# A change to a kernel

A Trainium2 kernel in Tile for eight cores. Each change is traced through the code before it is run; then its result is given, and at the end why.

## The inputs

From the reference program:

~~~python
kernel_name = 'mk_perceiver_d1_seqx_r4_de3200'
~~~

The reference program's inputs, by name, type and shape, before any split over the cores:

~~~text
x: bfloat16 [128, 32, 256]
ctx_1024: bfloat16 [128, 257, 256]
L0_xattn_Wq: bfloat16 [256, 256]
L0_xattn_bq: bfloat16 [256]
L0_xattn_Wk: bfloat16 [256, 256]
L0_xattn_bk: bfloat16 [256]
L0_xattn_Wv: bfloat16 [256, 256]
L0_xattn_bv: bfloat16 [256]
L0_xattn_Wo: bfloat16 [256, 256]
L0_xattn_bo: bfloat16 [256]
L0_attn_q_w: bfloat16 [256, 256]
L0_attn_q_b: bfloat16 [256]
L0_attn_k_w: bfloat16 [256, 256]
L0_attn_k_b: bfloat16 [256]
L0_attn_v_w: bfloat16 [256, 256]
L0_attn_v_b: bfloat16 [256]
L0_attn_o_w: bfloat16 [256, 256]
L0_attn_o_b: bfloat16 [256]
L0_attn_qn_scale: bfloat16 [256]
L0_attn_kn_scale: bfloat16 [256]
L0_ffn_gate_w: bfloat16 [256, 8]
L0_ffn_gate_b: bfloat16 [8]
L0_ffn_w1: bfloat16 [8, 256, 1024]
L0_ffn_b1: bfloat16 [8, 1024]
L0_ffn_w2: bfloat16 [8, 1024, 256]
L0_ffn_b2: bfloat16 [8, 256]
~~~

## The kernel

This version passes the check below.

~~~python
import ml_dtypes
import numpy as np
import concourse.bass as bass
from concourse import mybir
dt = mybir.dt
AF = mybir.ActivationFunctionType
ALU = mybir.AluOpType
AX = mybir.AxisListType
ET = mybir.EngineType
F32, BF, F16 = dt.float32, dt.bfloat16, dt.float16
NCORE = 8
NB = 16
NG = 4
D = 256
H = 16
SL = 64
CAP = 160
SAFE = 140.0
SHIFT = 60.0
def input_shard_spec():
    return {}
class _Pack:
    def __init__(self):
        self.cols, self.at, self.n = [], {}, 0
    def add(self, name, arr):
        a = np.zeros((128, arr.shape[1]), np.float32)
        a[: arr.shape[0]] = arr
        self.at[name] = (self.n, arr.shape[0], arr.shape[1])
        self.cols.append(a)
        self.n += a.shape[1]
    def array(self):
        return np.ascontiguousarray(np.concatenate(self.cols, 1))
def _constants():
    p = np.arange(128)
    k = _Pack()
    k.add("ident", np.eye(128, dtype=np.float32))
    inv = 1.0 / 10000.0 ** (np.arange(0, 16, 2, dtype=np.float32) / np.float32(16))
    fr = np.arange(32, dtype=np.float32)[:, None] * inv.astype(np.float32)[None, :]
    emb = np.concatenate([fr, fr], -1).astype(np.float32)
    cos = np.cos(emb).astype(np.float32).T[p % 16]
    sin = np.sin(emb).astype(np.float32).T[p % 16]
    k.add("cos4", cos * 0.25)
    k.add("sin4", sin * 0.25)
    k.add("cos", cos)
    k.add("sin", sin)
    k.add("par", np.stack([(p // 16) % 2 == 0, (p // 16) % 2 == 1], 1).astype(np.float32))
    k.add("maskh", (p[:, None] // 16 == np.arange(8)[None]).astype(np.float32))
    r64 = np.arange(64)
    hh = (r64 // 32) * 8 + r64 % 8
    bb = (r64 // 8) % 4
    k.add("vmask", (hh[:, None] == np.arange(16)[None]).astype(np.float32))
    k.add("pmask", (bb[:, None] == (p[None] // 32)).astype(np.float32))
    k.add("iota8", np.broadcast_to(np.arange(8, dtype=np.float32)[None], (128, 8)))
    h = _Pack()
    h.add("identb", np.eye(128, dtype=np.float32))
    h.add("ltf", (p[:, None] < p[None]).astype(np.float32))
    h.add("ltb", ((p[:, None] < p[None]) & (p[:, None] // 32 == p[None] // 32)).astype(np.float32))
    h.add("bsel", (np.arange(64)[None] % 16 == 4 * (np.arange(64)[None] // 16) + p[:, None] // 32).astype(np.float32))
    rot = np.zeros((128, 128), np.float32)
    ev = np.arange(0, 128, 2)
    rot[ev + 1, ev] = -1.0
    rot[ev, ev + 1] = 1.0
    h.add("rot", rot)
    j = np.arange(16)
    tok = np.arange(512)
    h.add("tl", (j[:, None] < (tok // 32)[None]).astype(np.float32))
    h.add("eq", (j[:, None] == (tok // 32)[None]).astype(np.float32))
    h.add("esel", (p[:, None] == (tok // 64)[None]).astype(np.float32))
    return k, h
def kernel(tc, ins, outs):
    nc = tc.nc
    out = outs[0]
    K, KH = _constants()
    ctab = nc.inline_tensor(K.array(), name="ctab")
    htab = nc.inline_tensor(KH.array().astype(ml_dtypes.bfloat16), name="htab")
    itab = nc.inline_tensor(np.ascontiguousarray(np.broadcast_to(np.arange(512, dtype=np.float16)[None], (128, 512))), name="itab")
    rm = np.zeros((8, 16, 8), np.float32)
    for r in range(8):
        rm[r, :, :r] = 1.0
    rtab = nc.inline_tensor(rm, name="rtab")
    from contextlib import ExitStack
    with ExitStack() as st:
        cst = st.enter_context(tc.tile_pool(name="cst", bufs=1))
        wk = st.enter_context(tc.tile_pool(name="wk", bufs=2))
        pp = st.enter_context(tc.tile_pool(name="pp", bufs=1, space=bass.MemoryType.PSUM))
        sbank = pp.tile([128, 2, 256], F32, tag="s", bufs=1, name="sbank")
        snext = [0]
        class _View:
            def __init__(self, ap):
                self.ap = ap
            def __getitem__(self, k):
                return self.ap[k]
        def ps(dtype=F32, shape=(128, 512), tag="x"):
            if tag != "s":
                return pp.tile(list(shape), dtype, tag=tag, bufs=1 if tag == "o" else 2, name="ps" + tag)
            snext[0] ^= 1
            n = 1
            for d in shape[1:]:
                n *= d
            ap = sbank[0:shape[0], snext[0]]
            if dtype != F32:
                ap = ap.bitcast(dtype)
            ap = ap[:, 0:n]
            if len(shape) > 2:
                names = "abcd"[:len(shape) - 1]
                ap = ap.rearrange("p (%s) -> p %s" % (" ".join(names), " ".join(names)), **{m: d for m, d in zip(names, shape[1:])})
            return _View(ap)
        sc = pp.tile([128, 4, 2, 256], F32, tag="sc", bufs=1, name="sc")
        half = [0]
        def next_half():
            half[0] ^= 1
            return half[0]
        pid = nc.sync.partition_id()
        ct_all = cst.tile([128, K.n], F32, name="ct_all")
        ch_all = cst.tile([128, KH.n], BF, name="ch_all")
        iota = cst.tile([128, 512], F16, name="iota")
        def C(name):
            o, rows, n = K.at[name]
            return ct_all[0:rows, o:o + n]
        def CH(name):
            o, rows, n = KH.at[name]
            return ch_all[0:rows, o:o + n]
        wnat = {}
        names = ["L0_xattn_Wq", "L0_xattn_Wk", "L0_xattn_Wv", "L0_xattn_Wo", "L0_attn_q_w", "L0_attn_k_w", "L0_attn_v_w", "L0_attn_o_w"]
        def load_w(nm, eng):
            t = cst.tile([128, 2, D], BF, tag="nat", bufs=5, name="nat")
            eng.dma_start(t[:], ins[nm][:, :].rearrange("(t p) c -> p t c", p=128))
            wnat[nm] = t
        xin = cst.tile([128, NG, D], BF, name="xin")
        xv = ins["x"][:, :, :].rearrange("(g jj r) q d -> r jj q g d", r=8, jj=4)
        for jj in range(4):
            nc.sync.dma_start(xin[32 * jj:32 * jj + 32], xv[bass.ds(pid, 1), jj].rearrange("o q g d -> (o q) g d"))
        nc.scalar.dma_start(ch_all[:], htab[:, :])
        nc.scalar.dma_start(ct_all[:], ctab[:, :])
        for nm in names[:3]:
            load_w(nm, nc.scalar)
        vrow = cst.tile([16, D], BF, name="vrow")
        nc.gpsimd.memset(vrow[:], 0.0)
        vn = ["L0_xattn_bq", "L0_xattn_bk", "L0_xattn_bv", "L0_attn_q_b", "L0_attn_k_b", "L0_attn_qn_scale", "L0_attn_kn_scale"]
        for i, nm in enumerate(vn):
            nc.gpsimd.dma_start(vrow[i:i + 1], ins[nm][:].rearrange("(o d) -> o d", o=1))
        cv = ins["ctx_1024"][:, :, :].rearrange("(j r) k d -> r j k d", r=8)
        ctx = cst.tile([128, NB, 512], BF, name="ctx")
        ctail = cst.tile([16, D], BF, name="ctail")
        def load_ctx(j0, n):
            for j in range(j0, j0 + n):
                nc.sync.dma_start(ctx[:, j], cv[bass.ds(pid, 1), j, 0:256, :].rearrange("o (p t) d -> p (o t d)", t=2))
        load_ctx(0, 2)
        nc.sync.dma_start(ctail[:], cv[bass.ds(pid, 1), :, 256, :].rearrange("o j d -> (o j) d"))
        load_ctx(2, 4)
        for nm in names[3:]:
            load_w(nm, nc.sync)
        load_ctx(6, 10)
        bc = cst.tile([128, 3, D], BF, name="bc")
        for i, nm in enumerate(["L0_xattn_bo", "L0_attn_v_b", "L0_attn_o_b"]):
            nc.gpsimd.dma_start(bc[:, i], ins[nm][:].rearrange("(o d) -> o d", o=1).broadcast_to([128, D]))
        gbc = cst.tile([128, 8], BF, name="gbc")
        nc.sync.dma_start(gbc[:], ins["L0_ffn_gate_b"][:].rearrange("(o d) -> o d", o=1).broadcast_to([128, 8]))
        gw_b = cst.tile([128, 2, 8], BF, name="gw_b")
        nc.sync.dma_start(gw_b[:], ins["L0_ffn_gate_w"][:, :].rearrange("(t p) e -> p t e", p=128))
        rmask = cst.tile([16, 8], F32, name="rmask")
        nc.sync.dma_start(rmask[:], rtab[bass.ds(pid, 1)].rearrange("o j r -> (o j) r"))
        b1p = cst.tile([128, 1024], BF, name="b1p")
        b2p = cst.tile([128, D], BF, name="b2p")
        nc.gpsimd.memset(b1p[:], 0.0)
        nc.gpsimd.memset(b2p[:], 0.0)
        nc.sync.dma_start(b1p[0:8], ins["L0_ffn_b1"][:, :])
        nc.sync.dma_start(b2p[0:8], ins["L0_ffn_b2"][:, :])
        nc.sync.dma_start(iota[:], itab[:, :])
        we = [None] * 8
        def load_expert(e, pool, tag):
            bufs = 6 if tag == "P" else 1
            t1 = pool.tile([128, 2, 1024], BF, tag=tag if tag == "P" else tag + "a", bufs=bufs, name="w1")
            nc.sync.dma_start(t1[:], ins["L0_ffn_w1"][e].rearrange("(t p) f -> p t f", p=128))
            t2 = pool.tile([128, 8, 256], BF, tag=tag if tag == "P" else tag + "b", bufs=bufs, name="w2")
            nc.sync.dma_start(t2[:], ins["L0_ffn_w2"][e].rearrange("(t p) d -> p t d", p=128))
            we[e] = (t1, t2)
        for e in range(5):
            load_expert(e, cst, "we%d" % e)
        nc.scalar.preload_act_table_set("natural_log_exp_and_others")
        ident = C("ident")
        identb = CH("identb")
        epsb = cst.tile([128, 3], F32, name="epsb")
        nc.vector.memset(epsb[:, 2:3], -SHIFT)
        nc.vector.memset(epsb[:, 0:1], 1e-5)
        nc.vector.memset(epsb[:, 1:2], 1e-13)
        ltfb, ltbb, bselb, eselb = CH("ltf"), CH("ltb"), CH("bsel"), CH("esel")
        onesb = cst.tile([128, 128], BF, name="onesb")
        nc.gpsimd.memset(onesb[:], 1.0)
        vf = cst.tile([128, 16, 2], F32, name="vf")
        vecT = cst.tile([128, 2, 16], BF, name="vecT")
        p = ps(BF, (128, 2, 16), "s")
        for ct in range(2):
            nc.tensor.transpose(p[:, ct, :], vrow[:, ct * 128:(ct + 1) * 128], identb[0:16, 0:16])
        nc.vector.tensor_copy(vecT[:], p[:])
        nc.vector.tensor_copy(vf[:].rearrange("p i c -> p c i"), p[:])
        p = ps(F32, (128, 2, 2), "s")
        for ct in range(2):
            nc.tensor.matmul(p[:, ct, :], lhsT=CH("rot"), rhs=vecT[:, ct, 3:5], start=True, stop=True)
        nc.vector.tensor_copy(vf[:, 8:10].rearrange("p i c -> p c i"), p[:])
        gwf = cst.tile([128, 2, 8], F32, name="gwf")
        nc.vector.tensor_copy(gwf[:], gw_b[:])
        def wT_ps(nm):
            p = ps(BF, (128, 2, 256))
            for ct in range(2):
                for ot in range(2):
                    nc.tensor.transpose(p[:, ct, ot * 128:(ot + 1) * 128], wnat[nm][:, ot, ct * 128:(ct + 1) * 128], identb)
            return p
        wT = {}
        def plain_wT(nm):
            t = cst.tile([128, 2, 256], BF, name="T_" + nm)
            nc.vector.tensor_copy(t[:], wT_ps(nm)[:])
            wT[nm] = t
        for nm in names[:3]:
            plain_wT(nm)
        def rsqrt_act(dst, src, bias, scale=1.0):
            nc.scalar.activation(dst, src, AF.Ln, bias=bias, scale=scale)
            nc.scalar.activation(dst, dst, AF.Exp, scale=-0.5)
        def mean_var(src, tag):
            s6 = wk.tile([128, 6], F32, tag="s6" + tag, name="s6")
            mv = wk.tile([128, 2], F32, tag="mv" + tag, name="mv")
            nc.vector.bn_stats(s6[:], src)
            nc.vector.bn_aggr(mv[:], s6[:])
            return mv
        def pair_T(src, tag, pt="s"):
            p = ps(F32, (128, 2, 128), pt)
            for ct in range(2):
                nc.tensor.transpose(p[:, ct, :], src[:, ct * 128:(ct + 1) * 128], ident)
            hi = wk.tile([128, 2, 128], F16, tag="hi" + tag, name="hi")
            lo = wk.tile([128, 2, 128], F16, tag="lo" + tag, name="lo")
            nc.scalar.copy(hi[:], p[:])
            nc.vector.tensor_sub(lo[:], p[:], hi[:])
            return hi, lo
        def make_q(g):
            mv = mean_var(xin[:, g], "l1")
            rs = wk.tile([128, 1], F32, tag="rs", name="rs")
            rsqrt_act(rs[:], mv[:, 1:2], epsb[:, 0:1])
            xn = wk.tile([128, D], F32, tag="xn", bufs=1, name="xn")
            nc.vector.tensor_scalar(xn[:], xin[:, g], mv[:, 0:1], rs[:], op0=ALU.subtract, op1=ALU.mult)
            hi, lo = pair_T(xn, "x")
            yield
            p = ps(F32, (128, 2, 128), "s")
            w = wT["L0_xattn_Wq"]
            for hg in range(2):
                n = 0
                for src in (hi, lo):
                    for kt in range(2):
                        nc.tensor.matmul(p[:, hg, :], lhsT=w[:, kt, hg * 128:(hg + 1) * 128], rhs=src[:, kt, :], start=n == 0, stop=n == 3)
                        n += 1
            q32 = wk.tile([128, 2, 128], F32, tag="q32", bufs=1, name="q32")
            for hg in range(2):
                nc.scalar.activation(q32[:, hg], p[:, hg], AF.Identity, bias=vf[:, 0, hg:hg + 1])
            qh = cst.tile([128, 2, 4, 2, 32], F16, name="qh%d" % g)
            ql = cst.tile([128, 2, 4, 2, 32], F16, name="ql%d" % g)
            q4 = q32[:].rearrange("p h (b q) -> p (h b) q", b=4)
            for par in range(2):
                m = C("par")[:, par:par + 1]
                oh = qh[:].rearrange("p h b r q -> p (h b) r q")[:, :, par]
                ol = ql[:].rearrange("p h b r q -> p (h b) r q")[:, :, par]
                nc.vector.tensor_scalar(oh, q4, m, None, op0=ALU.mult)
                nc.vector.scalar_tensor_tensor(ol, q4, m, oh, op0=ALU.mult, op1=ALU.subtract)
            qbd[g] = (qh, ql)
            qa = wk.tile([128, 2, 4, 32], F32, tag="xn", bufs=1, name="qa")
            nc.scalar.activation(qa[:].rearrange("p h b q -> p (h b q)"), q32[:].rearrange("p h q -> p (h q)"), AF.Abs)
            qm = wk.tile([128, 8], F32, tag="qm", name="qm")
            nc.vector.tensor_reduce(qm[:], qa[:].rearrange("p h b q -> p (h b) q"), axis=AX.X, op=ALU.max)
            qmh = cst.tile([128, 8, 8], F16, name="qmh%d" % g)
            nc.vector.tensor_tensor(qmh[:], qm[:].unsqueeze(2).to_broadcast([128, 8, 8]), C("maskh").unsqueeze(1).to_broadcast([128, 8, 8]), op=ALU.mult)
            qmx[g] = qmh
        qbd = [None] * NG
        qmx = [None] * NG
        nmax = cst.tile([128, NB], F32, name="nmax")
        scl = cst.tile([128, NB], F32, name="scl")
        def drain(*gens):
            gens = list(gens)
            while gens:
                for q in list(gens):
                    try:
                        next(q)
                    except StopIteration:
                        gens.remove(q)
        drain(make_q(0))
        p = ps(BF, (128, 2, 16))
        for ct in range(2):
            nc.tensor.transpose(p[:, ct, :], ctail[:, ct * 128:(ct + 1) * 128], identb[0:16, 0:16])
        ctT = cst.tile([128, 2, 16], BF, name="ctT")
        nc.vector.tensor_copy(ctT[:], p[:])
        ctR = cst.tile([128, 2, 4, 2, 4, 8], BF, name="ctR")
        for kt in range(2):
            for g in range(4):
                for a in range(2):
                    nc.gpsimd.tensor_copy(ctR[:, kt, g, a], ctT[:, kt, 4 * g:4 * g + 4].unsqueeze(2).to_broadcast([128, 4, 8]))
        p = ps(F32, (128, 2, 16))
        for hg in range(2):
            for kt in range(2):
                nc.tensor.matmul(p[:, hg, :], lhsT=wT["L0_xattn_Wk"][:, kt, hg * 128:(hg + 1) * 128], rhs=ctT[:, kt, :], start=kt == 0, stop=kt == 1)
        ktl = cst.tile([128, 2, 16], F32, name="ktl")
        for hg in range(2):
            nc.vector.tensor_scalar(ktl[:, hg], p[:, hg], vf[:, 1, hg:hg + 1], None, op0=ALU.add)
        kbd32 = cst.tile([128, 2, 16, 8], F32, name="kbd32")
        kbh = cst.tile([128, 2, 16, 8], F16, name="kbh")
        kbl = cst.tile([128, 2, 16, 8], F16, name="kbl")
        for hg in range(2):
            nc.vector.tensor_tensor(
                kbd32[:, hg], ktl[:, hg].unsqueeze(2).to_broadcast([128, 16, 8]),
                C("maskh").unsqueeze(1).to_broadcast([128, 16, 8]), op=ALU.mult)
        nc.vector.tensor_copy(kbh[:], kbd32[:])
        nc.vector.tensor_sub(kbl[:], kbd32[:], kbh[:])
        def tail(g):
            qh, ql = qbd[g]
            p = ps(F32, (64, 128))
            for hg in range(2):
                n = 0
                for kk, qq in ((kbh, qh), (kbh, ql), (kbl, qh)):
                    for par in range(2):
                        nc.tensor.matmul(p[32 * hg:32 * hg + 32, :], lhsT=kk[:, hg, 4 * g:4 * g + 4, :].rearrange("p b h -> p (b h)"),
                                         rhs=qq[:, hg, :, par, :], start=n == 0, stop=n == 5)
                        n += 1
            pm = wk.tile([64, 128], F32, tag="pm", name="pm")
            nc.vector.tensor_scalar(pm[:], p[:], SAFE, None, op0=ALU.min)
            nc.scalar.activation(pm[:], pm[:], AF.Exp, bias=epsb[0:64, 2:3])
            nc.gpsimd.tensor_tensor(pm[:], pm[:], C("pmask"), op=ALU.mult)
            p = ps(F32, (64, 256))
            for kt in range(2):
                nc.tensor.matmul(p[:], lhsT=ctR[:, kt, g].rearrange("p a b h -> p (a b h)"),
                                 rhs=wT["L0_xattn_Wv"][:, kt, :], start=kt == 0, stop=kt == 1)
            vb = wk.tile([64, 16, 17], F32, tag="vb", name="vb")
            nc.vector.tensor_tensor(vb[:, :, 0:16], p[:].rearrange("p (h d) -> p h d", h=16),
                                    C("vmask").unsqueeze(2).to_broadcast([64, 16, 16]), op=ALU.mult)
            nc.vector.tensor_copy(vb[:, :, 16:17], C("vmask").unsqueeze(2))
            return pm, vb
        NVX = 6
        vxs = []
        for i in range(NVX):
            t = cst.tile([128, 2, 16, 17], F32, tag="vx%d" % i, name="vx%d" % i)
            nc.gpsimd.memset(t[:, :, :, 16:17], 1.0)
            vxs.append(t)
        def kv(b2, res):
            cT = wk.tile([128, 2, 2, 256], BF, tag="cT", name="cT")
            p = ps(BF, (128, 2, 2, 256))
            for b in range(2):
                for ct in range(2):
                    for t in range(2):
                        nc.tensor.transpose(p[:, ct, b, t * 128:(t + 1) * 128],
                                            ctx[:, 2 * b2 + b, t * 256 + ct * 128:t * 256 + ct * 128 + 128], identb)
            nc.vector.tensor_copy(cT[:], p[:])
            yield
            kh = wk.tile([128, 2, 2, 256], F16, tag="kh", name="kh")
            kl = wk.tile([128, 2, 2, 256], F16, tag="kl", name="kl")
            for hg in range(2):
                p = ps(F32, (128, 2, 256))
                for kt in range(2):
                    nc.tensor.matmul(p[:], lhsT=wT["L0_xattn_Wk"][:, kt, hg * 128:(hg + 1) * 128], rhs=cT[:, kt], start=kt == 0, stop=kt == 1)
                nc.scalar.activation(kh[:, hg], p[:], AF.Identity, bias=vf[:, 1, hg:hg + 1])
                nc.vector.scalar_tensor_tensor(kl[:, hg], p[:], vf[:, 1, hg:hg + 1], kh[:, hg], op0=ALU.add, op1=ALU.subtract)
                yield
            def v_proj(b):
                p = ps(F32, (128, 2, 256))
                for t in range(2):
                    for kt in range(2):
                        nc.tensor.matmul(p[:, t, :], lhsT=cT[:, kt, b, t * 128:(t + 1) * 128], rhs=wT["L0_xattn_Wv"][:, kt, :], start=kt == 0, stop=kt == 1)
                vx = vxs[(2 * b2 + b) % NVX]
                src = p[:].rearrange("p t (h d) -> p (t h) d", h=16)
                dst = vx[:].rearrange("p t h e -> p (t h) e")[:, :, 0:16]
                nc.scalar.copy(dst, src)
            v_proj(0)
            yield
            ka = wk.tile([128, 2, 2, 256], F16, tag="ka", bufs=1, name="ka")
            nc.vector.tensor_scalar(ka[:].bitcast(dt.uint16), kh[:].bitcast(dt.uint16), 0x7FFF, None, op0=ALU.bitwise_and)
            p = ps(F32, (128, 2, 2, 2, 8), "x")
            qm = qmx[b2 // 2]
            for b in range(2):
                for t in range(2):
                    for hg in range(2):
                        nc.tensor.matmul(p[:, b, t, hg], lhsT=ka[:, hg, b, t * 128:(t + 1) * 128], rhs=qm[:, hg * 4 + (2 * b2 + b) % 4], start=True, stop=True)
            n0 = 2 * b2
            nc.vector.tensor_reduce(nmax[:, n0:n0 + 2], p[:].rearrange("p b t h e -> p b (t h e)"), axis=AX.X, op=ALU.max)
            nc.vector.tensor_scalar(nmax[:, n0:n0 + 2], nmax[:, n0:n0 + 2], 1.0 / SAFE, 1.0, op0=ALU.mult, op1=ALU.max)
            nc.vector.reciprocal(scl[:, n0:n0 + 2], nmax[:, n0:n0 + 2])
            yield
            v_proj(1)
            yield
            res.append((kh, kl))
        def scores(n, kh, kl):
            g, bb, b = n // 4, n % 4, n % 2
            qh, ql = qbd[g]
            hf = next_half()
            s4 = sc[:, :, hf].rearrange("p j (h t s) -> p j h t s", h=2, t=2)
            for hg in range(2):
                for t in range(2):
                    for i, (kk, qq) in enumerate(((kh, qh), (kh, ql), (kl, qh))):
                        for j in range(4):
                            s = slice(32 * j, 32 * j + 32)
                            nc.tensor.matmul(s4[:, j, hg, t, :], lhsT=kk[s, hg, b, t * 128:(t + 1) * 128],
                                             rhs=qq[s, hg, bb], start=i == 0, stop=i == 2)
            P = wk.tile([128, 4, 2, 2, 64], F32, tag="P", bufs=6, name="P")
            nc.scalar.activation(P[:].rearrange("p j h t s -> p j (h t s)"), sc[:, :, hf], AF.Exp, bias=epsb[:, 2:3], scale=scl[:, n:n + 1])
            return P
        xb = []
        x1 = [None] * NG
        x2 = cst.tile([128, NG, D], F32, name="x2")
        oh = cst.tile([128, NG, 8], F32, name="oh")
        tb = cst.tile([128, NG, D], BF, name="tb")
        lg = cst.tile([128, NG, 8], F32, name="lg")
        def proj_tok(hi, lo, nm, pt="s"):
            p = ps(F32, (128, 256), pt)
            n = 0
            for src in (hi, lo):
                for kt in range(2):
                    nc.tensor.matmul(p[:], lhsT=src[:, kt, :], rhs=wT[nm][:, kt, :], start=n == 0, stop=n == 3)
                    n += 1
            return p
        Os = {}
        def xattn_pv(g, Ps, pm, vb):
            O = pp.tile([128, 16, 17], F32, tag="o", bufs=1, name="psO")
            nc.tensor.matmul(O[:], lhsT=pm[:], rhs=vb[:], start=True, stop=False, skip_group_check=True)
            for h in range(16):
                hg, j, par = h // 8, (h % 8) // 2, h % 2
                for t in range(2):
                    for b in range(4):
                        nc.tensor.matmul(O[32 * b:32 * b + 32, h, :], lhsT=Ps[b][:, j, hg, t, 32 * par:32 * par + 32],
                                         rhs=vxs[(4 * g + b) % NVX][:, t, h, :], start=False, stop=(h == 15 and t == 1), skip_group_check=True)
            Os[g] = O
            yield
        def xattn_rest(g):
            O = Os[g]
            r = wk.tile([128, 16], F32, tag="r", name="r")
            nc.vector.reciprocal(r[:], O[:, :, 16])
            o = wk.tile([128, 256], F32, tag="o", name="o")
            nc.vector.tensor_tensor(o[:].rearrange("p (h d) -> p h d", h=16), O[:, :, 0:16], r[:].unsqueeze(2).to_broadcast([128, 16, 16]), op=ALU.mult)
            yield
            hi, lo = pair_T(o, "o", "s")
            yield
            y = proj_tok(hi, lo, "L0_xattn_Wo", "s")
            t = wk.tile([128, 256], F32, tag="x1", name="x1")
            nc.vector.tensor_tensor(t[:], y[:], xb[g][:], op=ALU.add)
            x1[g] = t
        def prep2():
            for nm in ("L0_xattn_Wo", "L0_attn_v_w", "L0_attn_o_w"):
                plain_wT(nm)
            p = ps(F32, (128, 256))
            for kt in range(2):
                nc.tensor.matmul(p[:], lhsT=vecT[:, kt, 2:3].to_broadcast([128, 128]), rhs=wT["L0_xattn_Wo"][:, kt, :], start=kt == 0, stop=kt == 1)
            bo = cst.tile([128, 256], F32, name="bo")
            nc.vector.tensor_tensor(bo[:], p[:], bc[:, 0], op=ALU.add)
            for g in range(NG):
                t = cst.tile([128, 256], F32, name="xb%d" % g)
                nc.gpsimd.tensor_tensor(t[:], xin[:, g], bo[:], op=ALU.add)
                xb.append(t)
            for i, nm in enumerate(("L0_attn_q_w", "L0_attn_k_w")):
                p = wT_ps(nm)
                f = wk.tile([128, 2, 256], F32, tag="wf", bufs=1, name="wf")
                for ct in range(2):
                    nc.vector.tensor_scalar(f[:, ct], p[:, ct], vf[:, 5 + i, ct:ct + 1], None, op0=ALU.mult)
                hl = cst.tile([128, 2, 2, 2, 256], F16, tag="whl%d" % i, name="whl%d" % i)
                nc.gpsimd.tensor_copy(hl[:, 0, 0], f[:])
                nc.gpsimd.tensor_sub(hl[:, 1, 0], f[:], hl[:, 0, 0])
                for z in range(2):
                    s = hl[:, z, 0].rearrange("p t (o two) -> p (t o) two", two=2)
                    d = hl[:, z, 1].rearrange("p t (o two) -> p (t o) two", two=2)
                    nc.gpsimd.tensor_scalar(d[:, :, 0:1], s[:, :, 1:2], -1.0, None, op0=ALU.mult)
                    nc.gpsimd.tensor_copy(d[:, :, 1:2], s[:, :, 0:1])
                wT[nm] = hl
        v4s = []
        for i in range(1):
            t = cst.tile([128, 4, 16, 17], F32, name="v4_%d" % i)
            nc.gpsimd.memset(t[:], 0.0)
            for b in range(4):
                nc.gpsimd.memset(t[32 * b:32 * b + 32, b, :, 16:17], 1.0)
            v4s.append(t)
        def self_attn(g):
            x = x1[g]
            mv = mean_var(x[:], "l2")
            rs = wk.tile([128, 2], F32, tag="rs2", name="rs2")
            rsqrt_act(rs[:, 0:1], mv[:, 1:2], epsb[:, 0:1])
            rsqrt_act(rs[:, 1:2], mv[:, 1:2], epsb[:, 1:2], scale=1.0 + 1e-8)
            ratio = wk.tile([128, 1], F32, tag="ratio", name="ratio")
            rr = wk.tile([128, 1], F32, tag="rr", name="rr")
            nc.vector.reciprocal(rr[:], rs[:, 1:2])
            nc.vector.tensor_tensor(ratio[:], rs[:, 0:1], rr[:], op=ALU.mult)
            z = wk.tile([128, 256], F32, tag="z", bufs=1, name="z")
            nc.vector.tensor_scalar(z[:], x[:], mv[:, 0:1], rs[:, 1:2], op0=ALU.subtract, op1=ALU.mult)
            yield
            hi, lo = pair_T(z, "z")
            yield
            p = proj_tok(hi, lo, "L0_attn_v_w")
            vt = wk.tile([128, 256], F32, tag="vt", bufs=1, name="vt")
            nc.vector.scalar_tensor_tensor(vt[:], p[:], ratio[:], bc[:, 1], op0=ALU.mult, op1=ALU.add)
            v4 = v4s[0]
            for b in range(4):
                s = slice(32 * b, 32 * b + 32)
                nc.gpsimd.tensor_copy(v4[s, b, :, 0:16], vt[s].rearrange("p (h d) -> p h d", h=16))
            res = []
            for i, nm in enumerate(("L0_attn_q_w", "L0_attn_k_w")):
                hl = wT[nm]
                tt = []
                for rot in range(2):
                    p = ps(F32, (128, 2, 128), "s")
                    for hg in range(2):
                        n = 0
                        for wz, src in ((0, hi), (0, lo), (1, hi)):
                            for kt in range(2):
                                nc.tensor.matmul(p[:, hg, :], lhsT=hl[:, wz, rot, kt, hg * 128:(hg + 1) * 128], rhs=src[:, kt, :], start=n == 0, stop=n == 5)
                                n += 1
                    tab = C(("cos4", "sin4", "cos", "sin")[2 * i + rot])
                    t = wk.tile([128, 2, 4, 32], F32, tag="rt%d" % rot, name="rt")
                    for hg in range(2):
                        nc.vector.scalar_tensor_tensor(
                            t[:, hg], p[:, hg].rearrange("p (b q) -> p b q", b=4),
                            vf[:, (3 + i) if rot == 0 else (8 + i), hg:hg + 1],
                            tab.unsqueeze(1).to_broadcast([128, 4, 32]), op0=ALU.add, op1=ALU.mult)
                    tt.append(t)
                    yield
                f = wk.tile([128, 2, 4, 32], F32, tag="qk%d" % i, name="qk")
                nc.gpsimd.tensor_tensor(f[:], tt[0][:], tt[1][:], op=ALU.add)
                res.append(f)
            qf, kf = res
            qb = wk.tile([128, 2, 4, 2, 32], F32, tag="qb", bufs=1, name="qb")
            for par in range(2):
                nc.scalar.mul(qb[:].rearrange("p h b r q -> p (h b) r q")[:, :, par], qf[:].rearrange("p h b q -> p (h b) q"), C("par")[:, par:par + 1])
            yield
            hf = next_half()
            for hg in range(2):
                for j in range(4):
                    s = slice(32 * j, 32 * j + 32)
                    for b in range(4):
                        nc.tensor.matmul(sc[32 * b:32 * b + 32, j, hf, hg * 64:hg * 64 + 64], lhsT=kf[s, hg, b, :], rhs=qb[s, hg, b], start=True, stop=True, skip_group_check=True)
            w = wk.tile([128, 4, 128], F32, tag="sw", bufs=1, name="sw")
            nc.vector.tensor_scalar(w[:], sc[:, :, hf, 0:128], -44.0, None, op0=ALU.max)
            nc.scalar.activation(w[:], w[:], AF.Exp, scale=-1.0)
            nc.scalar.activation(w[:], w[:], AF.Ln, bias=1.0)
            nc.scalar.activation(w[:], w[:], AF.Exp, scale=-1.0)
            yield
            yield
            O = pp.tile([128, 16, 17], F32, tag="o", bufs=1, name="psO2")
            for h in range(16):
                hg, j, par = h // 8, (h % 8) // 2, h % 2
                for b in range(4):
                    c0 = hg * 64 + par * 32
                    nc.tensor.matmul(O[32 * b:32 * b + 32, h, :], lhsT=w[:, j, c0:c0 + 32], rhs=v4[:, b, h, :], start=True, stop=True, skip_group_check=True)
            r = wk.tile([128, 16], F32, tag="r", name="r")
            nc.vector.tensor_scalar(r[:], O[:, :, 16], 1e-8, None, op0=ALU.add)
            nc.vector.reciprocal(r[:], r[:])
            o = wk.tile([128, 256], F32, tag="o", name="o")
            nc.vector.tensor_tensor(o[:].rearrange("p (h d) -> p h d", h=16), O[:, :, 0:16], r[:].unsqueeze(2).to_broadcast([128, 16, 16]), op=ALU.mult)
            yield
            hi, lo = pair_T(o, "o2")
            yield
            xo = wk.tile([128, 256], F32, tag="xo", bufs=1, name="xo")
            nc.gpsimd.tensor_tensor(xo[:], x[:], bc[:, 2], op=ALU.add)
            y = proj_tok(hi, lo, "L0_attn_o_w")
            nc.vector.tensor_tensor(x2[:, g], y[:], xo[:], op=ALU.add)
            yield
            mv = mean_var(x2[:, g], "l3")
            rs = wk.tile([128, 1], F32, tag="rs3", name="rs3")
            rsqrt_act(rs[:], mv[:, 1:2], epsb[:, 0:1])
            t = wk.tile([128, 256], F32, tag="t", bufs=1, name="t")
            nc.vector.tensor_scalar(t[:], x2[:, g], mv[:, 0:1], rs[:], op0=ALU.subtract, op1=ALU.mult)
            nc.gpsimd.tensor_copy(tb[:, g], t[:])
            yield
            p = ps(F32, (128, 2, 128), "s")
            for ct in range(2):
                nc.tensor.transpose(p[:, ct, :], t[:, ct * 128:(ct + 1) * 128], ident)
            tT = wk.tile([128, 2, 128], F32, tag="tT", bufs=1, name="tT")
            nc.scalar.copy(tT[:], p[:])
            yield
            p = ps(F32, (128, 8), "s")
            for kt in range(2):
                nc.tensor.matmul(p[:], lhsT=tT[:, kt, :], rhs=gwf[:, kt, :], start=kt == 0, stop=kt == 1)
            nc.vector.tensor_tensor(lg[:, g], p[:], gbc[:], op=ALU.add)
        def chain(*gens):
            for q in gens:
                yield from q
        def steps(q, n):
            for _ in range(n):
                if next(q, 0) == 0:
                    return
        kvs = {}
        def kvgen(n):
            res = []
            kvs[n] = res
            yield from kv(n, res)
        steps(make_q(1), 99)
        steps(kvgen(0), 99)
        side = iter(())
        for n in range(8):
            g = n // 2
            nxt = kvgen(n + 1) if n < 7 else iter(())
            if n % 2 == 0:
                Ps = []
                pmvb = tail(g)
            for b in range(2):
                Ps.append(scores(2 * n + b, *kvs[n][0]))
                for _ in range(3):
                    steps(nxt, 1)
                    steps(side, 1)
                if n % 2 == 1:
                    steps(side, 1)
            steps(nxt, 99)
            if n == 0:
                prep2()
            if n < 2:
                steps(make_q(n + 2), 99)
            if n % 2 == 1:
                steps(side, 99)
                steps(xattn_pv(g, Ps, *pmvb), 99)
                side = chain(xattn_rest(g), self_attn(g))
        steps(side, 99)
        for e in range(5, 8):
            load_expert(e, wk, "P")
        mx = wk.tile([128, NG], F32, tag="mx", name="mx")
        nc.vector.tensor_reduce(mx[:], lg[:], axis=AX.X, op=ALU.max)
        ex = wk.tile([128, NG, 8], F32, tag="ex", name="ex")
        nc.vector.tensor_tensor(ex[:], lg[:], mx[:].unsqueeze(2).to_broadcast([128, NG, 8]), op=ALU.subtract)
        i8 = C("iota8").unsqueeze(1).to_broadcast([128, NG, 8])
        cand = wk.tile([128, NG, 8], F32, tag="cand", name="cand")
        nc.vector.tensor_scalar(cand[:], ex[:], 0.0, 64.0, op0=ALU.is_lt, op1=ALU.mult)
        nc.vector.tensor_tensor(cand[:], cand[:], i8, op=ALU.add)
        idx = wk.tile([128, NG], F32, tag="idx", name="idx")
        nc.vector.tensor_reduce(idx[:], cand[:], axis=AX.X, op=ALU.min)
        nc.vector.tensor_tensor(oh[:], i8, idx[:].unsqueeze(2).to_broadcast([128, NG, 8]), op=ALU.is_equal)
        ohb = cst.tile([128, NG, 8], BF, name="ohb")
        nc.vector.tensor_copy(ohb[:], oh[:])
        nc.scalar.activation(ex[:], ex[:], AF.Exp)
        gate = wk.tile([128, NG], F32, tag="gate", name="gate")
        nc.vector.tensor_reduce(gate[:], ex[:], axis=AX.X, op=ALU.add)
        nc.vector.reciprocal(gate[:], gate[:])
        p = ps(F32, (16, 8))
        for g in range(NG):
            nc.tensor.matmul(p[:], lhsT=bselb[:, 16 * g:16 * g + 16], rhs=ohb[:, g], start=g == 0, stop=g == NG - 1)
        cnt = cst.tile([16, 8], F32, name="cnt")
        nc.vector.tensor_copy(cnt[:], p[:])
        cnts = cst.tile([16, 8, 8], F32, name="cnts")
        groups = [list(range(8))]
        with tc.collective(replica_groups=groups, shared_outs=[cnts[:]], sems=1) as cc:
            (recv,) = cc.sems
            inc = cc.remote_dma_broadcast_einops(cnts[:], cnt[:], remote_sem=recv, repeat="R p f -> S p R f")
            cc.wait_inc(recv, inc, acquire=[cnts[:]])
        rk = ps(F32, (128, NG, 8))
        for g in range(NG):
            for g2 in range(g + 1):
                nc.tensor.matmul(rk[:, g, :], lhsT=(ltfb if g2 == g else onesb[:]), rhs=ohb[:, g2], start=g2 == 0, stop=g2 == g)
        tmp = wk.tile([128, NG, 8], F32, tag="tmp", name="tmp")
        nc.vector.tensor_tensor(tmp[:], rk[:], oh[:], op=ALU.mult)
        rank = cst.tile([128, NG], F32, name="rank")
        nc.vector.tensor_reduce(rank[:], tmp[:], axis=AX.X, op=ALU.add)
        slot = wk.tile([128, NG], F32, tag="slot", name="slot")
        nc.vector.scalar_tensor_tensor(slot[:], idx[:], float(SL), rank[:], op0=ALU.mult, op1=ALU.add)
        ov = wk.tile([128, NG], F32, tag="ov", name="ov")
        nc.vector.tensor_scalar(ov[:], rank[:], float(SL), -4096.0, op0=ALU.is_ge, op1=ALU.mult)
        nc.vector.tensor_tensor(slot[:], slot[:], ov[:], op=ALU.add)
        S = cst.tile([128, NG, 512], BF, tag="whl0", name="S")
        for g in range(NG):
            nc.vector.tensor_scalar(S[:, g], iota[:], slot[:, g:g + 1], None, op0=ALU.is_equal)
        DT = cst.tile([128, 2, 512], BF, tag="vx2", name="DT")
        for ct in range(2):
            p = ps()
            for g in range(NG):
                nc.tensor.matmul(p[:], lhsT=tb[:, g, ct * 128:(ct + 1) * 128], rhs=S[:, g], start=g == 0, stop=g == NG - 1)
            if ct == 0:
                nc.scalar.copy(DT[:, ct], p[:])
            else:
                nc.vector.tensor_copy(DT[:, ct], p[:])
        ST = cst.tile([128, NG, 4, 128], BF, tag="whl1", name="ST")
        for g in range(NG):
            p = ps(BF, (128, 4, 128))
            for q in range(4):
                nc.tensor.transpose(p[:, q, :], S[:, g, q * 128:(q + 1) * 128], identb)
            nc.vector.tensor_copy(ST[:, g], p[:])
        Y = cst.tile([128, 4, 256], BF, tag="vx0", name="Y")
        hTs = {}
        def ffn_h(e):
            p = ps(F32, (128, 8, 64))
            for ft in range(8):
                f0 = ft * 128
                for kt in range(2):
                    nc.tensor.matmul(p[:, ft, :], lhsT=we[e][0][:, kt, f0:f0 + 128], rhs=DT[:, kt, e * 64:(e + 1) * 64], start=kt == 0, stop=False)
                nc.tensor.matmul(p[:, ft, :], lhsT=b1p[:, f0:f0 + 128], rhs=eselb[:, e * 64:(e + 1) * 64], start=False, stop=True)
            hT = wk.tile([128, 8, 64], BF, tag="kh" if e % 2 else "kl", name="hT")
            nc.scalar.activation(hT[:], p[:], AF.Gelu_apprx_tanh)
            hTs[e] = hT
        def ffn_y(e0):
            yp = ps(F32, (128, 256), "s")
            for ft in range(9):
                for e in (e0, e0 + 1):
                    o = yp[64 * (e % 2):64 * (e % 2) + 64]
                    if ft < 8:
                        nc.tensor.matmul(o, lhsT=hTs[e][:, ft, :], rhs=we[e][1][:, ft, :], start=ft == 0, stop=False, skip_group_check=True)
                    else:
                        nc.tensor.matmul(o, lhsT=eselb[:, e * 64:(e + 1) * 64], rhs=b2p[:], start=False, stop=True, skip_group_check=True)
            nc.vector.tensor_copy(Y[:, e0 // 2], yp[:])
        for e in range(0, 8, 2):
            ffn_h(e)
            ffn_h(e + 1)
            if e >= 2:
                ffn_y(e - 2)
        ffn_y(6)
        T = wk.tile([16, 2, 8], F32, tag="T", name="T")
        nc.vector.tensor_reduce(T[:, 0], cnts[:].rearrange("p r e -> p e r"), axis=AX.X, op=ALU.add)
        cm = wk.tile([16, 8, 8], F32, tag="cm", name="cm")
        nc.vector.tensor_tensor(cm[:], cnts[:], rmask[:].unsqueeze(2).to_broadcast([16, 8, 8]), op=ALU.mult)
        nc.vector.tensor_reduce(T[:, 1], cm[:].rearrange("p r e -> p e r"), axis=AX.X, op=ALU.add)
        Tb = wk.tile([16, 2, 8], BF, tag="Tb", name="Tb")
        nc.vector.tensor_scalar(Tb[:], T[:], 256.0, None, op0=ALU.min)
        pos = ps(F32, (128, NG, 8))
        for g in range(NG):
            c = slice(128 * g, 128 * g + 128)
            nc.tensor.matmul(pos[:, g], lhsT=ltbb, rhs=ohb[:, g], start=True, stop=False)
            nc.tensor.matmul(pos[:, g], lhsT=CH("tl")[:, c], rhs=Tb[:, 0], start=False, stop=False)
            nc.tensor.matmul(pos[:, g], lhsT=CH("eq")[:, c], rhs=Tb[:, 1], start=False, stop=True)
        tmp2 = wk.tile([128, NG, 8], F32, tag="tmp2", name="tmp2")
        nc.vector.tensor_tensor(tmp2[:], pos[:], oh[:], op=ALU.mult)
        gk = wk.tile([128, NG], F32, tag="gk", name="gk")
        nc.vector.tensor_reduce(gk[:], tmp2[:], axis=AX.X, op=ALU.add)
        nc.vector.tensor_scalar(gk[:], gk[:], float(CAP) - 0.5, None, op0=ALU.is_lt)
        nc.vector.tensor_tensor(gk[:], gk[:], gate[:], op=ALU.mult)
        fin = cst.tile([128, NG, D], BF, tag="vx1", name="fin")
        for g in range(NG):
            p = ps(F32, (128, 256))
            for q in range(4):
                nc.tensor.matmul(p[:], lhsT=ST[:, g, q, :], rhs=Y[:, q, :], start=q == 0, stop=q == 3)
            nc.vector.scalar_tensor_tensor(fin[:, g], p[:], gk[:, g:g + 1], x2[:, g], op0=ALU.mult, op1=ALU.add)
        every = ctx[:].rearrange("p (r a) d -> p r (a d)", r=8)
        with tc.collective(replica_groups=groups, shared_outs=[every], sems=1) as cc:
            (recv,) = cc.sems
            inc = cc.remote_dma_broadcast_einops(every, fin[:].rearrange("p g d -> p (g d)"), remote_sem=recv, repeat="R p f -> S p R f")
            cc.wait_inc(recv, inc, acquire=[every])
        ov_ = out[:, :, :].rearrange("(g jj r) q d -> g jj q r d", jj=4, r=8)
        for g in range(NG):
            for jj in range(4):
                nc.sync.dma_start(ov_[g, jj], every[32 * jj:32 * jj + 32, :, g * D:(g + 1) * D])
~~~

## The check

Each version is built for the chip and then run in the instruction-level simulator with its race detector on. The run must end, and the outputs must be finite and agree with the reference within bounds. A version can fail by a data race, a semaphore race, a deadlock, NaN or inf, wrong values, a read of memory that it has not written, or a refusal by the build. The simulator fills memory that was never written with NaN and refuses most reads of bytes that still belong to an earlier tile. Tile gives a tile its slot at its first write; tiles of one tag take their slots in the order in which the code first writes them, while other ready work may be reordered; a deadlock over slots is found when the kernel is built. The race detector takes semaphore waits and drains, with what follows from them, as order. Queue order serves between TensorE's matmuls and transposes, except in the row-tile case below; on another engine it does not order a compute instruction's write after an earlier compute instruction's read, whatever the distance. It also counts as data races, when nothing orders them, two engines on one PSUM bank and 32-partition quadrant, reads included; two matmuls from different row tiles of one tiling mode into one bank and quadrant; and two Pool instructions in which different Q7 cores both read or both write the same 16 partitions, the cores being counted from each operand's start partition. A wait on an engine's compute instruction covers its earlier compute instructions. Most reads of SBUF or PSUM bytes last written under another tensor's name are refused, padding included.

## Change 1, to the kernel above

~~~diff
--- before.py
+++ after.py
@@ -90,9 +90,15 @@
                 self.ap = ap
             def __getitem__(self, k):
                 return self.ap[k]
+        obank = pp.tile([128, 512], F32, tag="o", bufs=1, name="obank")
+        def warm(rhs, n):
+            for _ in range(n):
+                nc.tensor.matmul(obank[:, 384:512], lhsT=identb, rhs=rhs, start=True, stop=True, skip_group_check=True)
+        def o_view():
+            return _View(obank[:, 0:272].rearrange("p (h e) -> p h e", h=16))
         def ps(dtype=F32, shape=(128, 512), tag="x"):
             if tag != "s":
-                return pp.tile(list(shape), dtype, tag=tag, bufs=1 if tag == "o" else 2, name="ps" + tag)
+                return pp.tile(list(shape), dtype, tag=tag, bufs=2, name="ps" + tag)
             snext[0] ^= 1
             n = 1
             for d in shape[1:]:
@@ -412,7 +418,7 @@
             return p
         Os = {}
         def xattn_pv(g, Ps, pm, vb):
-            O = pp.tile([128, 16, 17], F32, tag="o", bufs=1, name="psO")
+            O = o_view()
             nc.tensor.matmul(O[:], lhsT=pm[:], rhs=vb[:], start=True, stop=False, skip_group_check=True)
             for h in range(16):
                 hg, j, par = h // 8, (h % 8) // 2, h % 2
@@ -484,6 +490,7 @@
             hi, lo = pair_T(z, "z")
             yield
             p = proj_tok(hi, lo, "L0_attn_v_w")
+            warm(hi[:, 0, :], 8)
             vt = wk.tile([128, 256], F32, tag="vt", bufs=1, name="vt")
             nc.vector.scalar_tensor_tensor(vt[:], p[:], ratio[:], bc[:, 1], op0=ALU.mult, op1=ALU.add)
             v4 = v4s[0]
@@ -510,6 +517,7 @@
                             vf[:, (3 + i) if rot == 0 else (8 + i), hg:hg + 1],
                             tab.unsqueeze(1).to_broadcast([128, 4, 32]), op0=ALU.add, op1=ALU.mult)
                     tt.append(t)
+                    warm(t[:, 0].rearrange("p b q -> p (b q)").bitcast(BF)[:, 1:256:2], 6)
                     yield
                 f = wk.tile([128, 2, 4, 32], F32, tag="qk%d" % i, name="qk")
                 nc.gpsimd.tensor_tensor(f[:], tt[0][:], tt[1][:], op=ALU.add)
@@ -528,11 +536,13 @@
             w = wk.tile([128, 4, 128], F32, tag="sw", bufs=1, name="sw")
             nc.vector.tensor_scalar(w[:], sc[:, :, hf, 0:128], -44.0, None, op0=ALU.max)
             nc.scalar.activation(w[:], w[:], AF.Exp, scale=-1.0)
+            warm(w[:, 0].bitcast(BF)[:, 1:256:2], 12)
             nc.scalar.activation(w[:], w[:], AF.Ln, bias=1.0)
+            warm(w[:, 1].bitcast(BF)[:, 1:256:2], 12)
             nc.scalar.activation(w[:], w[:], AF.Exp, scale=-1.0)
             yield
             yield
-            O = pp.tile([128, 16, 17], F32, tag="o", bufs=1, name="psO2")
+            O = o_view()
             for h in range(16):
                 hg, j, par = h // 8, (h % 8) // 2, h % 2
                 for b in range(4):
@@ -543,19 +553,23 @@
             nc.vector.reciprocal(r[:], r[:])
             o = wk.tile([128, 256], F32, tag="o", name="o")
             nc.vector.tensor_tensor(o[:].rearrange("p (h d) -> p h d", h=16), O[:, :, 0:16], r[:].unsqueeze(2).to_broadcast([128, 16, 16]), op=ALU.mult)
+            warm(o[:, 0:128].bitcast(BF)[:, 1:256:2], 10)
             yield
             hi, lo = pair_T(o, "o2")
+            warm(hi[:, 0, :], 10)
             yield
             xo = wk.tile([128, 256], F32, tag="xo", bufs=1, name="xo")
             nc.gpsimd.tensor_tensor(xo[:], x[:], bc[:, 2], op=ALU.add)
             y = proj_tok(hi, lo, "L0_attn_o_w")
             nc.vector.tensor_tensor(x2[:, g], y[:], xo[:], op=ALU.add)
+            warm(x2[:, g, 0:128].bitcast(BF)[:, 1:256:2], 12)
             yield
             mv = mean_var(x2[:, g], "l3")
             rs = wk.tile([128, 1], F32, tag="rs3", name="rs3")
             rsqrt_act(rs[:], mv[:, 1:2], epsb[:, 0:1])
             t = wk.tile([128, 256], F32, tag="t", bufs=1, name="t")
             nc.vector.tensor_scalar(t[:], x2[:, g], mv[:, 0:1], rs[:], op0=ALU.subtract, op1=ALU.mult)
+            warm(t[:, 0:128].bitcast(BF)[:, 1:256:2], 10)
             nc.gpsimd.tensor_copy(tb[:, g], t[:])
             yield
             p = ps(F32, (128, 2, 128), "s")
~~~

### Trace

1. Hunks in diff order.
- Hunk 1 adds `obank`, a PSUM tile [128, 512] F32, tag "o", bufs=1. It adds `warm(rhs, n)`, which issues n matmuls into `obank[:, 384:512]`, and `o_view()`, a 16×17 view over columns 0:272. `ps` loses its tag "o" case.
- Hunk 2: `xattn_pv` takes `o_view()` instead of its own tile.
- Hunks 3 and 4: `warm` on `hi` (tag hiz), 8 times, and on each `rt` tile, 6 times.
- Hunk 5: `warm` on `w[:, 0]` and `w[:, 1]` (tag sw), 12 times each, between in-place activations; the O of `self_attn` becomes `o_view()`.
- Hunk 6: `warm` on `o`, `hi` (hio2), `x2[:, g]` and `t`.

2. PSUM space. A bank is 2 KiB per partition. `sbank` is 2·256·4 = 2048 bytes, one bank. `sc` is 4·2·256·4 = 8192 bytes, four banks, one per j. Tag "x" has two bufs, two banks. Tag "o" was a 16·17·4 = 1088-byte tile padded to one bank and is now 2048 bytes, one bank. The sum is 1+4+2+1 = 8 banks, the whole of PSUM. The old tag "o" tiles `psO` and `psO2` are both replaced, and no remaining call passes tag "o" to `ps`, so nothing else wants that slot and no slot wait can arise over it.

3. Names. `warm` uses `identb`, which is assigned later in `kernel`. It is a closure variable, and the first call happens inside `self_attn`, reached from `side` at n = 2, long after `identb = CH("identb")`. `o_view` returns a `_View` over an AP, so `O[:]`, `O[32 * b:32 * b + 32, h, :]` and `O[:, :, 16]` index an AP of shape [128, 16, 17]. This closes.

4. Operands of `warm`. The stationary operand is `identb`, bf16 [128, 128]. The output is 128 fp32 columns, bytes 1536 to 2048 of one bank, so it does not cross a bank. `hi[:, 0, :]` is F16 [128, 128]; bf16 against F16 is the pairing `proj_tok` also issues, 2-byte types on both sides. For the others, `t[:, 0]` of `rt` is [128, 4, 32], flattened to 128 F32, bitcast to 256 bf16, and `1:256:2` gives 128 elements. Likewise `w[:, 0]`, `w[:, 1]`, `o[:, 0:128]`, `x2[:, g, 0:128]` and `t[:, 0:128]` are contiguous runs of 128 F32. The start is 2 bytes into a word; the Trainium skill's SBUF page asks only for a multiple of the element size, which is 2. The pattern is legal.

5. Can the odd halves be NaN or inf? The odd bf16 of a little-endian F32 is its sign, exponent and top mantissa, so a finite F32 truncates to a finite bf16. The largest candidate is `w` after Exp with the argument clamped at -44: about e^44 = 1.3e19, finite in bf16 and fp32. The product with 0 and 1 entries stays finite. After Ln it is at most about 44. Columns 384:512 are never read.

6. Are the rhs bytes written first? The `rt` loop writes `t[:, hg]` for hg 0 and 1 before `warm(t[:, 0])`. `w[:]` is written in full by `tensor_scalar`, then by Exp. `o`, `x2[:, g]` and `t` are each written by the line above. `hi` comes from `pair_T`, which writes all of it. All reads keep the tile's own name.

7. In-place `w`: TensorE reads `w[:, 0]` 12 times and the next activation overwrites `w`. That is a write after a read across engines. The accesses go through the tile, so Tile records the dependency and emits a semaphore from TensorE to ScalarE. The next such pair, `w[:, 1]` before the last Exp, is the same. The `rt`, `hi`, `o` and `t` slots are released only after all accessors, the warm matmuls included. No wait points backward in code order, so no cycle appears.

8. Does the warm `start=True` destroy an accumulation in O? The PSUM page of the Trainium skill says `first_mm` clears the written bits of the whole bank on the quadrants touched. M = 128 touches all four quadrants, so a warm matmul landing inside the group of `xattn_pv` would make the next `start=False` matmul overwrite. The group is one start over 272 columns, then 16·2·4 = 128 matmuls with `start=False`.

In code order: at n = 1 `side` is empty, `xattn_pv(0)` is emitted through in one go with its only yield after the last matmul, and then `side` is set. At n = 2 and 3 the side runs; at n = 3 `steps(side, 99)` finishes all warm calls of g = 0 before `xattn_pv(1)` starts. At n = 5 and 7 it is the same; the last `side` drains after the loop. No warm call stands inside a group in code order.

9. Could the scheduler move a late warm, such as the one on `t` that waits on VectorE, behind the first matmul of `xattn_pv(1)`? Columns 384:512 and 0:272 are disjoint in bytes, so the question is whether an edge exists. Both belong to one tensor, `obank`, in one bank. Tile tracks PSUM dependencies at bank level: a same-bank pair of two engines is serialized, and two TensorE instructions get queue order. With that order kept, the 10 warm matmuls precede the group's start matmul. The group then clears the bits itself and accumulates undisturbed. The residual doubt is how strictly the scheduler keeps that queue order on disjoint columns; separate tiles used to make it moot.

10. `self_attn`'s own O: 64 matmuls, each `start=True, stop=True`. Only bits are cleared, never data, so earlier outputs in the bank survive both each other and any warm matmul. Reading `O[:, :, 16]` and `O[:, :, 0:16]` afterwards gives the right sums.

11. PSUM collisions. VectorE reads O in `xattn_rest` and `self_attn` while warm matmuls target the same bank and quadrants. In `self_attn` `warm(o...)` follows the VectorE multiply through its read of `o`, and that multiply is the last reader of O; a wait on it covers the earlier `tensor_scalar` on `O[:, :, 16]`. In `xattn_rest` the reads precede every warm call: the first warm needs `hi` of z, which needs `x1`, which descends from `o`. The next reader, `xattn_rest(g+1)`, must follow the earlier warms by the same-bank tracking. `xattn_pv(g+1)` writes after the reads by the write-after-read dependency on the view.

12. Row tiles. `warm` has K = 128 from partition 0. The O matmuls have K = 128, and the pm matmul has K = 64 from partition 0. No two sit on different row tiles of one mode, so queue order between TensorE instructions suffices. The M = 32 outputs are column tiles, which may share a bank.

13. Weighing. No memory, operand or initialisation fault was found, and the added reads get waits. The riskiest access is `warm`'s `start=True` into the bank that holds O's long group. It is closed by `steps(side, 99)` standing before `steps(xattn_pv(g, Ps, *pmvb), 99)`, together with same-bank order on `obank`. If that order were not kept, wrong values would follow. The forecast is a pass.

Verdict before the run: it passes the check (chance of passing: 85 in 100).

### Result

The version passed the check.

## Why change 1 passed

A near version produced NaN or inf:

~~~text
concourse.bass_interp.WorkerFailure: Worker process crashed during simulation: 1 (exit code 1), 2 (exit code 1), 3 (exit code 1), 4 (exit code 1), 5 (exit code 1), 6 (exit code 1), 7 (exit code 1), 8 (exit code 1)
Worker 1 raised bass_rust.NonfiniteError: rt_1247 has 19 nan elements, 0.115966796875%
(The other workers' errors are in this exception's `raised`, and on stderr.)
~~~

From that version to this one:

~~~diff
--- before.py
+++ after.py
@@ -518,5 +518,5 @@
                             tab.unsqueeze(1).to_broadcast([128, 4, 32]), op0=ALU.add, op1=ALU.mult)
                     tt.append(t)
-                    warm(t[:, 0].rearrange("p b q -> p (b q)").bitcast(BF)[:, 0:128], 6)
+                    warm(t[:, 0].rearrange("p b q -> p (b q)").bitcast(BF)[:, 1:256:2], 6)
                     yield
                 f = wk.tile([128, 2, 4, 32], F32, tag="qk%d" % i, name="qk")
@@ -537,7 +537,7 @@
             nc.vector.tensor_scalar(w[:], sc[:, :, hf, 0:128], -44.0, None, op0=ALU.max)
             nc.scalar.activation(w[:], w[:], AF.Exp, scale=-1.0)
-            warm(w[:, 0].bitcast(BF)[:, 0:128], 12)
+            warm(w[:, 0].bitcast(BF)[:, 1:256:2], 12)
             nc.scalar.activation(w[:], w[:], AF.Ln, bias=1.0)
-            warm(w[:, 1].bitcast(BF)[:, 0:128], 12)
+            warm(w[:, 1].bitcast(BF)[:, 1:256:2], 12)
             nc.scalar.activation(w[:], w[:], AF.Exp, scale=-1.0)
             yield
@@ -554,5 +554,5 @@
             o = wk.tile([128, 256], F32, tag="o", name="o")
             nc.vector.tensor_tensor(o[:].rearrange("p (h d) -> p h d", h=16), O[:, :, 0:16], r[:].unsqueeze(2).to_broadcast([128, 16, 16]), op=ALU.mult)
-            warm(o[:, 0:64].bitcast(BF), 10)
+            warm(o[:, 0:128].bitcast(BF)[:, 1:256:2], 10)
             yield
             hi, lo = pair_T(o, "o2")
@@ -563,5 +563,5 @@
             y = proj_tok(hi, lo, "L0_attn_o_w")
             nc.vector.tensor_tensor(x2[:, g], y[:], xo[:], op=ALU.add)
-            warm(x2[:, g, 0:64].bitcast(BF), 12)
+            warm(x2[:, g, 0:128].bitcast(BF)[:, 1:256:2], 12)
             yield
             mv = mean_var(x2[:, g], "l3")
@@ -570,5 +570,5 @@
             t = wk.tile([128, 256], F32, tag="t", bufs=1, name="t")
             nc.vector.tensor_scalar(t[:], x2[:, g], mv[:, 0:1], rs[:], op0=ALU.subtract, op1=ALU.mult)
-            warm(t[:, 0:64].bitcast(BF), 10)
+            warm(t[:, 0:128].bitcast(BF)[:, 1:256:2], 10)
             nc.gpsimd.tensor_copy(tb[:, g], t[:])
             yield
~~~

The easiest place to break was the bit pattern fed to TensorE. `warm` views fp32 tiles as bf16. An fp32 word holds two 16-bit halves, and only the upper one carries the sign, the exponent and the leading mantissa bits. `[:, 1:256:2]` takes that half of each of 128 words, so a finite fp32 gives a bf16 truncation. The operand is finite even for `w` after Exp, since `-44.0` bounds it.

The near version's `[:, 0:128]` took both halves of the first 64 words. The lower half is raw mantissa, and some patterns have an all-ones bf16 exponent, which is NaN or inf. The message names `rt_1247` with 19 nan elements. 0.115966796875% of 16384 is 19, which is 128 × 128, the size of that view. It therefore names the tile of the `rt` line; the other bitcast lines carried the same exposure, but the run stopped before showing them (not run). The junk columns 384:512 are never read, yet the check counts non-finite values on the way.

The other risk is `start=True` in the bank of the long O group. The PSUM page says it clears bits, not data, across the bank. `steps(side, 99)` emits every earlier `warm` before `xattn_pv` opens its group, and that generator yields only after its last matmul.

On a chip. No chip run of this version is shown, and a pass in the simulator leaves that open.

The trace in hindsight. The forecast was right. Step 5 decided it: the odd halves are finite truncations, which the near version's NaN message bears out. Step 8 carried the accumulation risk, correctly.

Step 12 is right that "No two sit on different row tiles of one mode": the group of `xattn_pv` has only one K = 64 matmul, from partition 0, and every other matmul into `obank` has K = 128. Step 8's count, 16·2·4 = 128, is right, as are the 8 banks of step 2 and the 64 of step 10.

Step 9 left open how strictly the scheduler keeps TensorE order on disjoint columns; the pass settles it for this build's schedule only.

To carry over. When fp32 data is bitcast to bf16 as a matmul operand, check which 16-bit half each element takes: the lower half is arbitrary mantissa bits and can be NaN or inf, even if the product is never read.
